# A change to a kernel

A Trainium2 kernel in raw Bass. Each change is traced through the code before it is run; then its result is given, and at the end why.

## The inputs

From the reference program:

~~~python
kernel_name = 'mk_metaformer_d1_conv_nchw128_r2_715e45'
~~~

The reference program's inputs, by name, type and shape:

~~~text
x: float32 [8, 64, 96, 96]
L0_conv_qkv_w: float32 [96, 32]
L0_conv_lepe_w: float32 [32, 1, 3, 3]
L0_conv_bias_table: float32 [49, 8]
L0_ffn_router_w: float32 [64, 8]
L0_ffn_router_b: float32 [8]
L0_ffn_expert_w: float32 [8, 64, 64]
L0_ffn_expert_b: float32 [8, 64]
~~~

## The kernel

This version passes the check below.

~~~python
from contextlib import ExitStack
import numpy as np
import concourse.bass as bass
from concourse import mybir
FP32 = mybir.dt.float32
BF16 = mybir.dt.bfloat16
ALU = mybir.AluOpType
ACT = mybir.ActivationFunctionType
AX = mybir.AxisListType
B, C, H, W = 8, 64, 96, 96
CH = C // 2
HEADS, HD = 8, 4
SP = 4
TOK = SP * SP
E = 8
ROLL = 2
STRIPS = H // SP
SPX = SP * W
WIN = W // SP
UW = 8
UNITS = WIN // UW
UPX = UW * TOK
KEYS = 4 * TOK
UK = UW * KEYS
PADW = W + 2
TSLOT = 2 * UNITS
TBLK = SPX // 128
GE = 2 * E
N_UNIT, N_STRIP, N_TILE = B * STRIPS * UNITS, B * STRIPS, B * STRIPS // 2
IMT = STRIPS // 2
LN1_EPS, LN2_EPS = 1e-6, 1e-5
POOL_TAPS = 3
LAG = dict(
    centre=0, variance=1, store_xn=2, load_strips=9, value=11, query_key=12,
    spread_k=13, turn_v=14, place_bias=15, spread_v=17, score=16, shift=17,
    turn_p=19, product=20, divide=23,
    tap_products=15, pool_taps=16, taps=19, add_taps=24,
    store_z=24, load_tile=33, y_first=37, y_second=38, tile_sum=39, tile_variance=40, router=41, logits=42,
    take_logits=43, gates=45, gap_exp=46, turn_gates=47, pair_yn=47, store_gates=48, spread_gates=49,
    expert_bias=52, products=53, experts=54, tile_out=56)
PERIOD = STRIPS * UNITS
DEPTH = LAG["tile_out"]
HEAD = -(-DEPTH // PERIOD) * PERIOD
PAIRS = E // 2
PRODUCT_AT = {(0, 1): 0, (1, 0): 1, (1, 1): 2, (2, 0): 3}
EXPERT_AT = {(0, 0): 0, (1, 0): 1, (1, 1): 2, (2, 0): 3}
class Slot:
    def __init__(self, number, turn=None):
        self.n, self.turn = number, turn
    def _item(self, lag, span, total):
        at = self.n - LAG[lag]
        if self.turn is None and not 0 <= at // span < total:
            return None
        k = at // span
        return (k if self.turn is None else self.turn * (PERIOD // span) + k), k
    def unit(self, lag):
        return self._item(lag, 1, N_UNIT)
    def strip(self, lag):
        return self._item(lag, UNITS, N_STRIP) if (self.n - LAG[lag]) % UNITS == 0 else None
    def in_strip(self, lag):
        got = self._item(lag, UNITS, N_STRIP)
        return got and (*got, (self.n - LAG[lag]) % UNITS)
    def tile(self, lag):
        return self._item(lag, TSLOT, N_TILE) if (self.n - LAG[lag]) % TSLOT == 0 else None
    def in_tile(self, lag):
        got = self._item(lag, TSLOT, N_TILE)
        return got and (*got, (self.n - LAG[lag]) % TSLOT)
    def image(self, r, per_image):
        return r // per_image if self.turn is None else self.turn + r // per_image
    def later(self, residue, least):
        assert self.turn is None or residue >= least
        return residue >= least
def strips_to(s, count):
    return min(count, N_STRIP) if s.turn is None else count
def tiles_to(s, count):
    return min(count, N_TILE) if s.turn is None else count
def units_to(s, count):
    return min(count, N_UNIT) if s.turn is None else count
def pipeline(eng, body):
    turns = (N_UNIT - HEAD) // PERIOD - 1
    for n in range(HEAD):
        body(Slot(n))
    with eng.Fori(0, turns) as turn:
        for n in range(HEAD, HEAD + PERIOD):
            body(Slot(n, turn))
    for n in range(HEAD + turns * PERIOD, N_UNIT + DEPTH + 1):
        body(Slot(n))
def _constants():
    p = np.arange(128)
    g = p // CH
    o32 = np.arange(CH)[None, :]
    same64 = (p[:, None] // C == p[None, :] // C).astype(np.float32)
    parts = {
        "ident": np.eye(128),
        "centre": np.eye(128) - same64 / C,
        "mean": same64 / C,
        "mask_q": ((p[:, None] // 16 & 1) == np.arange(2)[None, :]) * HD ** -0.5,
        "ones": (g[:, None] == o32 // 16 * 2 + o32 // 2 % 2) & (p[:, None] // TOK % 2 == o32 % 2),
        "rank": np.tile(E - np.arange(E), (128, 1)),
        "eps1": np.full((128, 1), LN1_EPS),
        "eps2": np.full((128, 1), LN2_EPS),
    }
    return {name: a.astype(np.float32) for name, a in parts.items()}
def _place(parts):
    at, cols = {}, 0
    for name, a in parts.items():
        at[name] = (cols, a.shape[1])
        cols += a.shape[1]
    return at, cols
CONSTS = _constants()
TABLE_AT, TABLE_COLS = _place({**CONSTS, "wq": CONSTS["ident"], "wk": CONSTS["ident"], "wv": CONSTS["ident"],
                               "wo": CONSTS["ident"], "taps": np.zeros((128, 9)), "bias": np.zeros((128, KEYS)),
                               "router": np.zeros((128, GE)), "router_bias": np.zeros((128, 1)),
                               "experts": np.zeros((128, E // 2 * C)), "expert_bias": np.zeros((128, 128))})
def tile_channels():
    return [half * CH + h * HEADS + c * 2 + y for c in range(4) for h in range(HD) for half in range(2) for y in range(2)]
def lay_tables(qkv_w, lepe_w, bias_table, router_w, router_b, expert_w, expert_b):
    t = np.zeros((128, TABLE_COLS), np.float32)
    def put(name, rows, col, value):
        at, n = TABLE_AT[name]
        t[:, at:at + n][rows, col] = value
    for name, a in CONSTS.items():
        put(name, slice(0, 128), slice(0, a.shape[1]), a)
    for g in range(4):
        roll, half = g // 2, g % 2
        rows = slice(g * CH, (g + 1) * CH)
        for h in range(HD):
            for m in range(HEADS):
                a, b, y = m // 4, m // 2 % 2, m % 2
                for part, name in ((0, "wq"), (1, "wk")):
                    put(name, rows, g * CH + a * 16 + h * 4 + m % 4, qkv_w[part * CH + h * HEADS + m])
                here = (h - 1) % HD if roll and a and b else h
                one = qkv_w[2 * CH + here * HEADS + m]
                put("wv", rows, g * CH + h * 8 + y * 4 + b * 2 + a, one)
                at = (a * 2 + b) * CH + roll * 16 + h * 4 + half * 2 + y
                put("wo", rows, at, one)
                put("taps", at, slice(0, 9), lepe_w[here * HEADS + m].reshape(9))
    for g in range(4):
        for a in range(2):
            for i in range(TOK):
                for m in range(4):
                    for j in range(TOK):
                        dr, dw = i // SP - j // SP + SP - 1, i % SP - j % SP + SP - 1
                        put("bias", g * CH + a * TOK + i, m * TOK + j, bias_table[dr * (2 * SP - 1) + dw, a * 4 + m])
    order = tile_channels()
    for half in range(2):
        rows = slice(half * C, (half + 1) * C)
        put("router", rows, slice(half * E, (half + 1) * E), router_w[order])
        for p in range(E // 2):
            put("experts", rows, slice(p * C, (p + 1) * C), expert_w[2 * p + half][np.ix_(order, order)])
        put("expert_bias", slice(half * E, (half + 1) * E), slice(half * C, (half + 1) * C), expert_b[:, order])
        put("router_bias", slice(half * E, (half + 1) * E), 0, router_b)
    return t
def metaformer_block(nc, x, x_tile, tables, out):
    ctx = ExitStack()
    with ctx:
        def sb(name, shape, dt=FP32):
            return ctx.enter_context(nc.sbuf_tensor(name, shape, dt))
        def sem(name):
            return ctx.enter_context(nc.semaphore(name))
        def sems(name):
            return [sem(name + "0"), sem(name + "1")]
        z = nc.dram_tensor("z", [B, 128, H * W], FP32, kind="Internal").ap()
        xn = nc.dram_tensor("xn", [B, C, H, W], FP32, kind="Internal").ap()
        gate_rows = nc.dram_tensor("gate_rows", [2, GE, SPX], FP32, kind="Internal").ap()
        table = sb("table", [128, TABLE_COLS])
        def const(name, rows=128):
            at, n = TABLE_AT[name]
            return table[0:rows, at:at + n]
        wq, wk, wv, wo, lepe_taps = const("wq"), const("wk"), const("wv"), const("wo"), const("taps")
        bias_tile = sb("bias_tile", [128, UW, KEYS])
        xa = sb("xa", [128, 2, SPX])
        xs = sb("xs", [128, 4, SPX])
        vpad = sb("vpad", [128, (H + 2) * PADW])
        sq = sb("sq", [128, 2, SPX])
        rstd = sb("rstd", [128, 2, SPX])
        k_sb = sb("k_sb", [128, 2, SPX])
        v_sb = sb("v_sb", [128, 2, SPX])
        vt = sb("vt", [128, 2, 8, WIN // 2, 4])
        qx = sb("qx", [128, 2, WIN, 2, TOK])
        kx = sb("kx", [128, 2, 4, SPX])
        vx = sb("vx", [128, 2, 32, 2, WIN // 2 * 4])
        prob = sb("prob", [128, 4, UK])
        probT = sb("probT", [128, 2, WIN, KEYS])
        row_max = sb("row_max", [128, 2, UW * 4])
        row_inv = sb("row_inv", [128, 2, SPX])
        att = sb("att", [128, 2, SPX])
        tap_sb = sb("tap_sb", [128, POOL_TAPS - 1, SPX])
        lepe_p = sb("lepe_p", [128, 2, SPX])
        lepe = sb("lepe", [128, 2, SPX])
        fin = sb("fin", [128, 2, SPX])
        xt = sb("xt", [128, 2, SPX])
        z0t = sb("z0t", [128, 2, SPX])
        z2t = sb("z2t", [128, 2, SPX])
        y = sb("y", [128, 4, SPX])
        yn = sb("yn", [128, 2, SPX])
        ysq = sb("ysq", [128, SPX])
        yrstd = sb("yrstd", [128, SPX])
        logitT = sb("logitT", [GE, SPX])
        logits = sb("logits", [128, TBLK * GE])
        gate_tmp = sb("gate_tmp", [128, 5, TBLK * GE])
        gate_vec = sb("gate_vec", [128, 6, TBLK * 2])
        gateT = sb("gateT", [GE, 2, SPX])
        gate_wide = sb("gate_wide", [128, PAIRS, 2, SPX])
        yn_pair = sb("yn_pair", [128, 2, 2, SPX])
        gx = sb("gx", [128, 2, 2, SPX])
        y_out = sb("y_out", [128, 2, SPX])
        banks = [ctx.enter_context(nc.psum_tensor(f"bank{n}", [128, 512], FP32)) for n in range(8)]
        bank_s, bank_o, bank_d, bank_p, bank_g, bank_f = banks[0:2], banks[2], banks[3], banks[4:6], banks[6], banks[7]
        table_loaded, const_made = sem("table_loaded"), sem("const_made")
        x_loaded, xn_stored, xs_loaded = sems("x_loaded"), sems("xn_stored"), sems("xs_loaded")
        xc_made, xc_saved, sq_made, var_made = sem("xc_made"), sem("xc_saved"), sem("sq_made"), sem("var_made")
        ln_made, rstd_made, xn_made = sem("ln_made"), sem("rstd_made"), sem("xn_made")
        v_made, v_saved, vo_made = sem("v_made"), sem("v_saved"), sem("vo_made")
        q_made, k_made, q_saved, k_saved = sem("q_made"), sem("k_made"), sem("q_saved"), sem("k_saved")
        v_copied, vt_made = sem("v_copied"), sem("vt_made")
        k_spread, v_spread, spread_cleared = sems("k_spread"), sems("v_spread"), sem("spread_cleared")
        banks_written, bias_made, bias_placed = sem("banks_written"), sem("bias_made"), sem("bias_placed")
        score_made, max_made, shifted = sem("score_made"), sem("max_made"), sem("shifted")
        exp_made, probT_made, pv_made = sem("exp_made"), sem("probT_made"), sem("pv_made")
        log_made, inv_made, picked = sem("log_made"), sem("inv_made"), sem("picked")
        tap_made, pool_lepe_made, lepe_step, fin_made = (
            sem("tap_made"), sem("pool_lepe_made"), sem("lepe_step"), sem("fin_made"))
        z_stored, tile_loaded, out_stored = sems("z_stored"), sems("tile_loaded"), sems("out_stored")
        y_step, y_made = sem("y_step"), sem("y_made")
        fc_made, fc_saved, fsq_made, fvar_made = sem("fc_made"), sem("fc_saved"), sem("fsq_made"), sem("fvar_made")
        fln_made, frstd_made, yn_made = sem("fln_made"), sem("frstd_made"), sem("yn_made")
        logitT_made, logitT_saved, logit_made = sem("logitT_made"), sem("logitT_saved"), sem("logit_made")
        logit_saved, gap_made, gap_exp, gate_step = (
            sem("logit_saved"), sem("gap_made"), sem("gap_exp"), sem("gate_step"))
        yn_paired = sems("yn_paired")
        gates_made, gateT_made, gateT_saved = sem("gates_made"), sem("gateT_made"), sem("gateT_saved")
        gate_stored, gate_spread = sems("gate_stored"), [sem(f"gate_spread{p}") for p in range(PAIRS)]
        gx_made, expert_made, y_out_made = sem("gx_made"), sem("expert_made"), sem("y_out_made")
        passed = sem("passed")
        def wait_alone(eng, signal, count):
            eng.wait_ge(signal, count)
            eng.sem_inc(passed, 1)
        def windows(rows):
            return rows.rearrange("p (r n w) -> p n r w", r=SP, w=SP)
        def by_window(flat):
            return flat.rearrange("p (n r w) -> p n r w", r=SP, w=SP)
        def vrows(r, dr, dw):
            at = (r % STRIPS) * (SP * PADW) + (dr + 1) * PADW
            return vpad[:, at:at + SP * PADW].rearrange("p (r w) -> p r w", w=PADW)[:, :, dw + 1:dw + 1 + W]
        def per_row(flat):
            return flat.rearrange("p (r j) -> p r j", j=TOK)
        def over_keys(vec):
            return vec.unsqueeze(2).broadcast_to([128, UW * 4, TOK])
        LOGITS_AT = SPX
        MM = nc.tensor.matmul
        N_SPREAD_CLEARED = 2
        XS_DMAS, TILE_DMAS, K_DMAS, V_DMAS, GATE_DMAS = 5, 10, 8, 16, 2
        block = ctx.enter_context(nc.Block())
        @block.sync
        def _(sp):
            sp.dma_start(table[:, :], tables).then_inc(table_loaded, 16)
            x_flat, xt_flat = x.rearrange("b c r w -> b c (r w)"), x_tile.rearrange("b c r w -> b c (r w)")
            xn_flat = xn.rearrange("b c r w -> b c (r w)")
            out_flat = out.rearrange("b c r w -> b c (r w)")
            def load_x(r, im):
                for half in range(2):
                    at = (r % IMT * (2 * SP) + half * SP) * W
                    sp.dma_start(xa[half * C:(half + 1) * C, r % 2, :],
                                 x_flat[bass.ds(im, 1)][:, :, at:at + SPX].rearrange("b c n -> c (b n)"))\
                        .then_inc(x_loaded[r % 2], 16)
            load_x(0, 0)
            def slot(s):
                ahead = s.n + 5
                if ahead % TSLOT == 0 and (s.turn is not None or ahead // TSLOT < N_TILE):
                    r = ahead // TSLOT
                    k = r if s.turn is None else s.turn * IMT + r
                    if r % IMT == 2:
                        wait_alone(sp, xn_stored[r % 2], k // 2 * 32)
                    load_x(r, s.image(r, IMT))
                if ti := s.tile("store_xn"):
                    k, r = ti
                    wait_alone(sp, xn_made, k + 1)
                    im = bass.ds(s.image(r, IMT), 1)
                    for half in range(2):
                        at = (r % IMT * (2 * SP) + half * SP) * W
                        sp.dma_start(xn_flat[im][:, :, at:at + SPX].rearrange("b c n -> c (b n)"),
                                     xa[half * C:(half + 1) * C, r % 2, :]).then_inc(xn_stored[r % 2], 16)
                if ti := s.tile("load_strips"):
                    k, r = ti
                    if r % IMT == 0:
                        wait_alone(sp, xn_stored[r % 2], (k // 2 + 1) * 32)
                    if r % IMT < IMT - 1:
                        wait_alone(sp, xn_stored[(r + 1) % 2], ((k + 1) // 2 + 1) * 32)
                    if s.later(r, 2):
                        wait_alone(sp, k_made, (k - 1) * 2)
                    im, ring, t = bass.ds(s.image(r, IMT), 1), r % 2, r % IMT
                    def put(rows, at, src_c, row, n):
                        sp.dma_start(xs[rows, 2 * ring:2 * ring + 2, :].rearrange("p a n -> p (a n)")[:, at * W:(at + n) * W],
                                     xn_flat[im][:, src_c, row * W:(row + n) * W]
                                     .rearrange("b c n -> c (b n)")).then_inc(xs_loaded[ring], 16)
                    put(slice(0, C), 0, slice(0, C), t * (2 * SP), 2 * SP)
                    for c_to, c_from, nch in ((0, ROLL, C - ROLL), (C - ROLL, 0, ROLL)):
                        rows, src = slice(C + c_to, C + c_to + nch), slice(c_from, c_from + nch)
                        put(rows, 0, src, t * (2 * SP) + ROLL, 2 * SP - ROLL)
                        put(rows, 2 * SP - ROLL, src, (t * (2 * SP) + 2 * SP) % H, ROLL)
                if st := s.strip("store_z"):
                    k, r = st
                    wait_alone(sp, fin_made, k + 1)
                    here = slice(r % STRIPS * SPX, (r % STRIPS + 1) * SPX)
                    sp.dma_start(z[bass.ds(s.image(r, STRIPS), 1)][:, :, here].rearrange("b c n -> c (b n)"),
                                 fin[:, r % 2, :]).then_inc(z_stored[r % 2], 16)
                if ti := s.tile("load_tile"):
                    k, r = ti
                    if s.turn is None:
                        last = min(2 * k + 4, N_STRIP)
                        counts = [(last + 1) // 2, last // 2]
                    else:
                        counts = [k + 2, k + 2]
                    for p in range(2):
                        wait_alone(sp, z_stored[p], counts[p] * 16)
                    if s.later(r, 2):
                        wait_alone(sp, y_made, k - 1)
                    t = (r + 1) % IMT
                    im = bass.ds(s.image(r, IMT), 1)
                    z_of = z[im].rearrange("b (c l q) n -> l b c q n", c=4, l=2)
                    def put_x(half):
                        at = (t * (2 * SP) + half * SP) * W
                        sp.dma_start(xt[half * C:(half + 1) * C, r % 2, :], xt_flat[im][:, :, at:at + SPX]
                                     .rearrange("b c n -> c (b n)")).then_inc(tile_loaded[r % 2], 16)
                    def put_z(dst, half, roll, c_to, c_from, n, at, row, rows):
                        part = half * C + c_to * TOK
                        sp.dma_start(dst[part:part + n * TOK, r % 2, at * W:(at + rows) * W],
                                     z_of[roll][:, c_from:c_from + n, :, row * W:(row + rows) * W]
                                     .rearrange("b c q n -> c q (b n)")).then_inc(tile_loaded[r % 2], 16)
                    def put_rolled(half, at, row, rows):
                        put_z(z2t, half, 1, 1, 0, 3, at, row, rows)
                        put_z(z2t, half, 1, 0, 3, 1, at, row, rows)
                    for half in range(2):
                        put_x(half)
                        put_z(z0t, half, 0, 0, 0, 4, 0, t * (2 * SP) + half * SP, SP)
                    put_rolled(0, 0, (t * (2 * SP) + H - ROLL) % H, ROLL)
                    put_rolled(0, ROLL, t * (2 * SP), SP - ROLL)
                    put_rolled(1, 0, t * (2 * SP) + SP - ROLL, SP)
                if ti := s.tile("store_gates"):
                    k, r = ti
                    wait_alone(sp, gateT_saved, k + 1)
                    if s.later(r, 2):
                        for p in range(PAIRS):
                            wait_alone(sp, gate_spread[p], (k - 1) * (GATE_DMAS * 16))
                    sp.dma_start(gate_rows[r % 2], gateT[:, r % 2, :]).then_inc(gate_stored[r % 2], 16)
                if (ti := s.in_tile("spread_gates")) and ti[2] < PAIRS:
                    k, r, p = ti
                    if p == 0:
                        wait_alone(sp, gate_stored[r % 2], (k // 2 + 1) * 16)
                    if s.later(r, 1):
                        wait_alone(sp, gx_made, (k - 1) * PAIRS + p + 1)
                    by_expert = gate_rows[r % 2].rearrange("(f p e) n -> e p f n", f=2, e=2)
                    for odd in range(2):
                        sp.dma_start(gate_wide[odd * C:(odd + 1) * C, p, :, :],
                                     by_expert[odd, p].unsqueeze(0).broadcast_to([C, 2, SPX]))\
                            .then_inc(gate_spread[p], 16)
                if ti := s.tile("tile_out"):
                    k, r = ti
                    wait_alone(sp, y_out_made, k + 1)
                    t = (r + 1) % IMT
                    im = bass.ds(s.image(r, IMT), 1)
                    for half in range(2):
                        sp.dma_start(out_flat[im][:, :, (t * (2 * SP) + half * SP) * W:(t * (2 * SP) + half * SP + SP) * W]
                                     .rearrange("b c n -> c (b n)"), y_out[half * C:(half + 1) * C, r % 2, :])\
                            .then_inc(out_stored[r % 2], 16)
            pipeline(sp, slot)
            for p in range(2):
                sp.wait_ge(out_stored[p], N_TILE // 2 * 32)
        @block.gpsimd
        def _(pool):
            G = nc.gpsimd
            G.memset(kx[:, :, :, :].rearrange("p a c n -> p (a c n)"), 0.0).then_inc(spread_cleared, 1)
            G.memset(vx[:, :, :, :, :].rearrange("p a c b n -> p (a c b n)"), 0.0).then_inc(spread_cleared, 1)
            pool.wait_ge(spread_cleared, N_SPREAD_CLEARED)
            def slot(s):
                if st := s.strip("spread_k"):
                    k, r = st
                    wait_alone(pool, k_saved, k + 1)
                    if s.later(r, 2):
                        wait_alone(pool, score_made, (k - 1) * UNITS)
                    for m in range(4):
                        for at, to in ((0, C), (C, 0)):
                            pool.dma_start(kx[to + m:to + C:4, r % 2, m, :], k_sb[at + m:at + C:4, r % 2, :])\
                                .then_inc(k_spread[r % 2], 16)
                if st := s.strip("spread_v"):
                    k, r = st
                    wait_alone(pool, vt_made, k + 1)
                    if s.later(r, 2):
                        wait_alone(pool, pv_made, (k - 1) * UNITS)
                    for g in range(4):
                        for x in range(2):
                            for odd in range(2):
                                to, at = g * CH + x * TOK, g * CH + odd * TOK
                                col = g // 2 * 16 + g % 2 * 2 + x
                                pool.dma_start(vx[to:to + TOK, r % 2, col:col + 13:4, odd, :],
                                               vt[at:at + TOK, r % 2, x::2, :, :].rearrange("p h n k -> p h (n k)"))\
                                    .then_inc(v_spread[r % 2], 16)
                if ti := s.tile("pair_yn"):
                    k, r = ti
                    wait_alone(pool, yn_made, k + 1)
                    if s.later(r, 2):
                        wait_alone(pool, gx_made, (k - 1) * PAIRS)
                    for half in range(2):
                        for to in range(2):
                            pool.dma_start(yn_pair[to * C:(to + 1) * C, r % 2, half, :],
                                           yn[half * C:(half + 1) * C, r % 2, :]).then_inc(yn_paired[r % 2], 16)
                if st := s.in_strip("pool_taps"):
                    k, kr, j = st
                    if j:
                        pool.wait_ge(tap_made, k * POOL_TAPS + (j + 1))
                        if j > 1:
                            pool.wait_ge(pool_lepe_made, k * (POOL_TAPS - 1) + (j - 1))
                        G.tensor_tensor(lepe_p[:, kr % 2, :], lepe_p[:, kr % 2, :], tap_sb[:, j - 1, :],
                                        ALU.add).then_inc(pool_lepe_made, 1)
            pipeline(pool, slot)
        @block.tensor
        def _(pe):
            pe.wait_ge(table_loaded, 16)
            for p in range(2):
                MM(bank_s[p][:, :], const("ident"), table[:, 0:UK], start=True, stop=True).then_inc(banks_written, 1)
            def slot(s):
                ex = s.in_tile("experts")
                def expert(place):
                    p = ex and EXPERT_AT.get((ex[2], place))
                    if p is None:
                        return
                    k, r, _ = ex
                    pe.wait_ge(gx_made, k * PAIRS + (p + 1))
                    for half in range(2):
                        last = MM(bank_f[half * C:(half + 1) * C, 0:SPX], const("experts")[:, p * C:(p + 1) * C], gx[:, p % 2, half, :],
                                  start=False, stop=(p == PAIRS - 1), skip_group_check=True)
                    last.then_inc(expert_made, 1)
                if u := s.unit("score"):
                    n, r = u
                    k, kr, j = s.in_strip("score")
                    if j == 0:
                        pe.wait_ge(k_spread[kr % 2], (k // 2 + 1) * (K_DMAS * 16))
                        pe.wait_ge(q_saved, (k + 1) * 2)
                    wait_alone(pe, bias_placed, n + 1)
                    for w in range(UW):
                        win = j * UW + w
                        for g in range(4):
                            at = slice(g * CH, g * CH + CH)
                            last = MM(bank_s[r % 2][at, w * KEYS:(w + 1) * KEYS],
                                      qx[at, kr % 2, win, :, :].rearrange("p a i -> p (a i)"),
                                      kx[at, kr % 2, :, win * TOK:(win + 1) * TOK],
                                      start=False, stop=(w == UW - 1), skip_group_check=True)
                    last.then_inc(score_made, 1)
                if ti := s.tile("turn_gates"):
                    k, r = ti
                    pe.wait_ge(gates_made, k + 1)
                    for blk in range(TBLK):
                        last = nc.tensor.transpose(bank_g[0:GE, blk * 128:(blk + 1) * 128],
                                                   gate_tmp[:, 4, blk * GE:(blk + 1) * GE], const("ident"))
                    last.then_inc(gateT_made, 1)
                expert(0)
                if ti := s.tile("variance"):
                    k, r = ti
                    pe.wait_ge(sq_made, k + 1)
                    if s.later(r, 2):
                        pe.wait_ge(k_saved, 2 * k - 3)
                    MM(bank_p[1][:, 0:SPX], const("mean"), sq[:, r % 2, :], start=True, stop=True).then_inc(var_made, 1)
                if st := s.strip("value"):
                    k, r = st
                    pe.wait_ge(xs_loaded[r // 2 % 2], (k // 4 + 1) * (XS_DMAS * 16))
                    if r % 2:
                        pe.wait_ge(sq_made, tiles_to(s, (k - 1) // 2 + 3))
                    if ti := s.tile("router"):
                        pe.wait_ge(fln_made, ti[0] + 1)
                    MM(bank_p[0][:, 0:SPX], wv, xs[:, r % 4, :], start=True, stop=True).then_inc(v_made, 1)
                    if r % 2:
                        pe.wait_ge(ln_made, tiles_to(s, (k - 1) // 2 + 3))
                    MM(bank_p[1][:, 0:SPX], wo, xs[:, r % 4, :], start=True, stop=True).then_inc(vo_made, 1)
                if st := s.strip("query_key"):
                    k, r = st
                    if ti := s.tile("logits"):
                        pe.wait_ge(logitT_saved, ti[0] + 1)
                    pe.wait_ge(v_saved, k + 1)
                    wait_alone(pe, v_copied, k + 1)
                    for g in range(4):
                        at, to = slice(g * CH, g * CH + CH), slice((g + 2) % 4 * CH, (g + 2) % 4 * CH + CH)
                        q_last = MM(bank_p[0][at, 0:SPX], wq[at, at], xs[at, r % 4, :], start=True, stop=True)
                        k_last = MM(bank_p[1][to, 0:SPX], wk[at, at], xs[at, r % 4, :], start=True, stop=True)
                    q_last.then_inc(q_made, 1)
                    k_last.then_inc(k_made, 1)
                expert(1)
                if ti := s.tile("logits"):
                    k, r = ti
                    if s.later(r, 1):
                        pe.wait_ge(gateT_saved, k)
                    wait_alone(pe, logitT_saved, k + 1)
                    for blk in range(TBLK):
                        last = nc.tensor.transpose(bank_g[:, LOGITS_AT + blk * GE:LOGITS_AT + (blk + 1) * GE],
                                                   logitT[:, blk * 128:(blk + 1) * 128], const("ident", GE)[:, 0:GE])
                    last.then_inc(logit_made, 1)
                if u := s.unit("product"):
                    n, r = u
                    k, kr, j = s.in_strip("product")
                    pe.wait_ge(probT_made, n + 1)
                    if j == 0:
                        pe.wait_ge(v_spread[kr % 2], (k // 2 + 1) * (V_DMAS * 16))
                        if s.later(kr, 1):
                            pe.wait_ge(picked, k)
                            pe.wait_ge(log_made, k)
                    for w in range(UW):
                        at = (j * UW + w)
                        for c in range(4):
                            ba = c % 2 * 2 + c // 2
                            last = MM(bank_o[32 * c:32 * c + 32, at * TOK:(at + 1) * TOK],
                                      vx[:, kr % 2, :, at % 2, at // 2 * 4 + ba],
                                      probT[:, kr % 2, at, ba * TOK:(ba + 1) * TOK], start=True, stop=True)
                    if j == UNITS - 1:
                        for c in range(4):
                            ba = c % 2 * 2 + c // 2
                            last = MM(bank_d[32 * c:32 * c + 32, 0:SPX], const("ones"),
                                      probT[:, kr % 2, :, ba * TOK:(ba + 1) * TOK], start=True, stop=True)
                    last.then_inc(pv_made, 1)
                if ti := s.tile("centre"):
                    k, r = ti
                    pe.wait_ge(x_loaded[r % 2], (k // 2 + 1) * 32)
                    if s.later(r, 2):
                        pe.wait_ge(q_saved, (2 * k - 3) * 2)
                    MM(bank_p[0][:, 0:SPX], const("centre"), xa[:, r % 2, :], start=True, stop=True).then_inc(xc_made, 1)
                if ti := s.tile("tile_sum"):
                    k, r = ti
                    pe.wait_ge(y_made, k + 1)
                    pe.wait_ge(k_saved, strips_to(s, 2 * k + 10))
                    MM(bank_p[1][:, 0:SPX], const("centre"), y[:, r % 4, :], start=True, stop=True).then_inc(fc_made, 1)
                if ti := s.tile("tile_variance"):
                    k, r = ti
                    pe.wait_ge(fsq_made, k + 1)
                    pe.wait_ge(q_saved, strips_to(s, 2 * k + 10) * 2)
                    MM(bank_p[0][:, 0:SPX], const("mean"), ysq[:, :], start=True, stop=True).then_inc(fvar_made, 1)
                if ti := s.tile("router"):
                    k, r = ti
                    pe.wait_ge(yn_made, k + 1)
                    pe.wait_ge(v_saved, strips_to(s, 2 * k + 11))
                    MM(bank_p[1][0:GE, 0:SPX], const("router"), yn[:, r % 2, :], start=True, stop=True)\
                        .then_inc(logitT_made, 1)
                if ti := s.tile("expert_bias"):
                    k, r = ti
                    if s.later(r, 1):
                        pe.wait_ge(y_out_made, k)
                    wait_alone(pe, gateT_saved, k + 1)
                    MM(bank_f[:, 0:SPX], const("expert_bias", GE), gateT[:, r % 2, :], start=True, stop=True)
            pipeline(pe, slot)
        @block.scalar
        def _(act):
            S = nc.scalar
            S.preload_act_table_set("natural_log_exp_and_others")
            act.wait_ge(table_loaded, 16)
            act.wait_ge(banks_written, 2)
            S.activation(bias_tile[:, :, :], const("bias").unsqueeze(1).broadcast_to([128, UW, KEYS]),
                         ACT.Copy).then_inc(bias_made, 1)
            act.wait_ge(bias_made, 1)
            act.wait_ge(const_made, 1)
            def slot(s):
                if ti := s.tile("gap_exp"):
                    act.wait_ge(gap_made, ti[0] + 1)
                    S.activation(gate_vec[:, 2, :], gate_vec[:, 2, :], ACT.Exp).then_inc(gap_exp, 1)
                if st := s.strip("divide"):
                    k, r = st
                    act.wait_ge(pv_made, (k + 1) * UNITS)
                    if s.later(r, 2):
                        act.wait_ge(picked, k - 1)
                    S.activation(row_inv[:, r % 2, :], bank_d[:, 0:SPX], ACT.Ln).then_inc(log_made, 1)
                    act.wait_ge(log_made, k + 1)
                    S.activation(row_inv[:, r % 2, :], row_inv[:, r % 2, :], ACT.Exp, scale=-1.0).then_inc(inv_made, 1)
                if ti := s.tile("turn_gates"):
                    k, r = ti
                    act.wait_ge(gateT_made, k + 1)
                    if s.later(r, 2):
                        act.wait_ge(expert_made, (k - 1) * PAIRS)
                    S.activation(gateT[:, r % 2, :], bank_g[0:GE, 0:SPX], ACT.Copy).then_inc(gateT_saved, 1)
                if ti := s.tile("variance"):
                    k, r = ti
                    act.wait_ge(var_made, k + 1)
                    S.activation(rstd[:, r % 2, :], bank_p[1][:, 0:SPX], ACT.Ln, bias=const("eps1")).then_inc(ln_made, 1)
                    act.wait_ge(ln_made, k + 1)
                    S.activation(rstd[:, r % 2, :], rstd[:, r % 2, :], ACT.Exp, scale=-0.5).then_inc(rstd_made, 1)
                if st := s.strip("value"):
                    k, r = st
                    act.wait_ge(v_made, k + 1)
                    if s.later(r, 2):
                        act.wait_ge(vt_made, k - 1)
                    S.activation(by_window(v_sb[:, r % 2, :]), windows(bank_p[0][:, 0:SPX]), ACT.Copy).then_inc(v_copied, 1)
                    act.wait_ge(vo_made, k + 1)
                    S.activation(vrows(r, 0, 0), bank_p[1][:, 0:SPX].rearrange("p (r w) -> p r w", w=W),
                                 ACT.Copy).then_inc(v_saved, 1)
                if u := s.unit("shift"):
                    n, r = u
                    act.wait_ge(shifted, n + 1)
                    S.activation(prob[:, r % 4, :], prob[:, r % 4, :], ACT.Exp).then_inc(exp_made, 1)
                if u := s.unit("place_bias"):
                    n, r = u
                    if s.later(r, 2):
                        act.wait_ge(shifted, n - 1)
                    S.activation(bank_s[r % 2][:, :], bias_tile[:, :, :].rearrange("p n k -> p (n k)"),
                                 ACT.Copy).then_inc(bias_placed, 1)
                if st := s.strip("query_key"):
                    k, r = st
                    if s.later(r, 2):
                        act.wait_ge(score_made, (k - 1) * UNITS)
                    act.wait_ge(q_made, k + 1)
                    for a in range(2):
                        S.activation(qx[:, r % 2, :, a, :].rearrange("p n (r w) -> p n r w", w=SP),
                                     windows(bank_p[0][:, 0:SPX]), ACT.Copy,
                                     scale=const("mask_q")[:, a:a + 1]).then_inc(q_saved, 1)
                if st := s.strip("query_key"):
                    k, r = st
                    act.wait_ge(k_made, k + 1)
                    if s.later(r, 2):
                        act.wait_ge(k_spread[r % 2], k // 2 * (K_DMAS * 16))
                    S.activation(by_window(k_sb[:, r % 2, :]), windows(bank_p[1][:, 0:SPX]),
                                 ACT.Copy).then_inc(k_saved, 1)
                if ti := s.tile("centre"):
                    k, r = ti
                    act.wait_ge(xc_made, k + 1)
                    S.activation(xa[:, r % 2, :], bank_p[0][:, 0:SPX], ACT.Copy).then_inc(xc_saved, 1)
                    S.activation(sq[:, r % 2, :], bank_p[0][:, 0:SPX], ACT.Square).then_inc(sq_made, 1)
                if st := s.in_strip("tap_products"):
                    k, r, j = st
                    if j == 0 and s.later(r, 2):
                        act.wait_ge(lepe_step, (k - 2) * (9 - POOL_TAPS) + 1)
                    elif j and r:
                        act.wait_ge(pool_lepe_made, (k - 1) * (POOL_TAPS - 1) + j)
                    product = tap_sb[:, j - 1, :] if j else lepe_p[:, r % 2, :]
                    S.activation(product.rearrange("p (r w) -> p r w", w=W), vrows(r, -1, j - 1), ACT.Copy,
                                 scale=lepe_taps[:, j:j + 1]).then_inc(tap_made, 1)
                if ti := s.tile("tile_sum"):
                    k, r = ti
                    act.wait_ge(fc_made, k + 1)
                    if s.later(r, 2):
                        act.wait_ge(yn_paired[r % 2], k // 2 * 64)
                    S.activation(yn[:, r % 2, :], bank_p[1][:, 0:SPX], ACT.Copy).then_inc(fc_saved, 1)
                    S.activation(ysq[:, :], bank_p[1][:, 0:SPX], ACT.Square).then_inc(fsq_made, 1)
                if ti := s.tile("tile_variance"):
                    k, r = ti
                    act.wait_ge(fvar_made, k + 1)
                    S.activation(yrstd[:, :], bank_p[0][:, 0:SPX], ACT.Ln, bias=const("eps2")).then_inc(fln_made, 1)
                    act.wait_ge(fln_made, k + 1)
                    S.activation(yrstd[:, :], yrstd[:, :], ACT.Exp, scale=-0.5).then_inc(frstd_made, 1)
                if ti := s.tile("router"):
                    k, r = ti
                    act.wait_ge(logitT_made, k + 1)
                    S.activation(logitT[:, :], bank_p[1][0:GE, 0:SPX], ACT.Identity,
                                 bias=const("router_bias", GE)).then_inc(logitT_saved, 1)
            pipeline(act, slot)
        @block.vector
        def _(dve):
            V = nc.vector
            V.memset(vpad[:, :], 0.0).then_inc(const_made, 1)
            dve.wait_ge(table_loaded, 16)
            GT = TBLK * 2
            def per_e(v):
                return v.rearrange("p (t e) -> p t e", e=E)
            def wide(vec):
                return vec.unsqueeze(2).broadcast_to([128, GT, E])
            rank = const("rank").unsqueeze(1).broadcast_to([128, GT, E])
            one1, one2, tmp, rest2, gates = (gate_tmp[:, k, :] for k in range(5))
            best1, best2, gap, vec, total, inv = (gate_vec[:, k, :] for k in range(6))
            GATE_SPLIT, GATE_STEPS = 12, 17
            def gate_step_of(s, k, r, at):
                if at == 0:
                    dve.wait_ge(logit_saved, k + 1)
                elif at == GATE_SPLIT:
                    dve.wait_ge(gap_exp, k + 1)
                else:
                    dve.wait_ge(gate_step, k * (GATE_STEPS - 2) + (at if at < GATE_SPLIT else at - 1))
                if at == 14 and s.later(r, 1):
                    dve.wait_ge(gateT_made, k)
                best, src, hot = (best1, logits[:, :], one1) if at < 6 else (best2, rest2, one2)
                choice = at if at < 5 else at - 6
                if choice == 0:
                    done = V.tensor_reduce(best, per_e(src), AX.X, ALU.max)
                elif choice == 1:
                    done = V.tensor_tensor(per_e(tmp), per_e(src), wide(best), ALU.is_equal)
                elif choice == 2:
                    done = V.tensor_tensor(per_e(tmp), per_e(tmp), rank, ALU.mult)
                elif choice == 3:
                    done = V.tensor_reduce(vec, per_e(tmp), AX.X, ALU.max)
                elif choice == 4:
                    done = V.tensor_tensor(per_e(hot), per_e(tmp), wide(vec), ALU.is_equal)
                elif at == 5:
                    done = V.scalar_tensor_tensor(rest2, one1, -3.0e38, logits[:, :], ALU.mult, ALU.add)
                elif at == 11:
                    done = V.tensor_tensor(gap, best2, best1, ALU.subtract)
                elif at == 12:
                    done = V.tensor_scalar(total, gap, 1.0, None, ALU.add)
                elif at == 13:
                    done = V.reciprocal(inv, total)
                elif at == 14:
                    done = V.tensor_tensor(per_e(gates), per_e(one2), wide(gap), ALU.mult)
                elif at == 15:
                    done = V.tensor_tensor(gates, gates, one1, ALU.add)
                else:
                    done = V.tensor_tensor(per_e(gates), per_e(gates), wide(inv), ALU.mult)
                done.then_inc(gap_made if at == 11 else gates_made if at == 16 else gate_step, 1)
            def slot(s):
                working = s.in_tile("gates")
                def gate_work(*steps):
                    if working and working[2] < 2:
                        for at in range(*steps[working[2]]):
                            gate_step_of(s, working[0], working[1], at)
                ex = s.in_tile("products")
                def gate_product(place):
                    p = ex and PRODUCT_AT.get((ex[2], place))
                    if p is None:
                        return
                    k, r, _ = ex
                    dve.wait_ge(gate_spread[p], (k + 1) * (GATE_DMAS * 16))
                    if p == 0:
                        dve.wait_ge(yn_paired[r % 2], (k // 2 + 1) * 64)
                    if r * PAIRS + p >= 2:
                        dve.wait_ge(expert_made, k * PAIRS + p - 1)
                    V.tensor_tensor(gx[:, p % 2, :, :], gate_wide[:, p, :, :], yn_pair[:, r % 2, :, :], ALU.mult)\
                        .then_inc(gx_made, 1)
                def tap(k, r, j):
                    acc = lepe[:, r % 2, :].rearrange("p (r w) -> p r w", w=W)
                    first = lepe_p[:, r % 2, :].rearrange("p (r w) -> p r w", w=W)
                    if j == 0:
                        dve.wait_ge(v_saved, strips_to(s, k + 2))
                        dve.wait_ge(pool_lepe_made, (k + 1) * (POOL_TAPS - 1))
                    else:
                        dve.wait_ge(lepe_step, k * (9 - POOL_TAPS) + j)
                    t = POOL_TAPS + j
                    V.scalar_tensor_tensor(acc, vrows(r, t // 3 - 1, t % 3 - 1), lepe_taps[:, t:t + 1],
                                           first if j == 0 else acc, ALU.mult, ALU.add).then_inc(lepe_step, 1)
                shift = s.unit("shift")
                if shift:
                    n, r = shift
                    dve.wait_ge(score_made, n + 1)
                    V.tensor_reduce(row_max[:, r % 2, :], per_row(bank_s[r % 2][:, :]), AX.X, ALU.max).then_inc(max_made, 1)
                gate_work((0, 1), (0, 0))
                if shift:
                    n, r = shift
                    dve.wait_ge(max_made, n + 1)
                    V.tensor_tensor(per_row(prob[:, r % 4, :]), per_row(bank_s[r % 2][:, :]),
                                    over_keys(row_max[:, r % 2, :]), ALU.subtract).then_inc(shifted, 1)
                gate_work((1, 2), (12, 13))
                gate_product(0)
                if yt := s.tile("tile_out"):
                    k, r = yt
                    dve.wait_ge(expert_made, (k + 1) * PAIRS)
                    if s.later(r, 2):
                        dve.wait_ge(out_stored[r % 2], k // 2 * 32)
                    V.tensor_tensor(y_out[:, r % 2, :], bank_f[:, 0:SPX], y[:, r % 4, :], ALU.add).then_inc(y_out_made, 1)
                if st := s.strip("divide"):
                    k, r = st
                    dve.wait_ge(inv_made, k + 1)
                    V.tensor_tensor(att[:, r % 2, :], bank_o[:, 0:SPX], row_inv[:, r % 2, :], ALU.mult).then_inc(picked, 1)
                gate_work((2, 3), (13, 14))
                if st := s.strip("turn_v"):
                    k, r = st
                    dve.wait_ge(v_copied, k + 1)
                    if s.later(r, 2):
                        dve.wait_ge(v_spread[r % 2], k // 2 * (V_DMAS * 16))
                    V.transpose(vt[:, r % 2, :, :, :].rearrange("p q n k -> p n q k"), v_sb[:, r % 2, :]).then_inc(vt_made, 1)
                if yt := s.tile("y_first"):
                    k, r = yt
                    dve.wait_ge(tile_loaded[r % 2], (k // 2 + 1) * (TILE_DMAS * 16))
                    if s.later(r, 4):
                        dve.wait_ge(y_out_made, k - 3)
                    V.tensor_tensor(y[:, r % 4, :], xt[:, r % 2, :], z0t[:, r % 2, :], ALU.add).then_inc(y_step, 1)
                if yt := s.tile("router"):
                    k, r = yt
                    dve.wait_ge(frstd_made, k + 1)
                    V.tensor_tensor(yn[:, r % 2, :], yn[:, r % 2, :], yrstd[:, :], ALU.mult).then_inc(yn_made, 1)
                if ti := s.tile("take_logits"):
                    k, r = ti
                    dve.wait_ge(logit_made, k + 1)
                    V.tensor_copy(logits[:, :], bank_g[:, LOGITS_AT:LOGITS_AT + TBLK * GE]).then_inc(logit_saved, 1)
                gate_work((3, 4), (14, 15))
                if yt := s.tile("y_second"):
                    k, r = yt
                    dve.wait_ge(y_step, k + 1)
                    V.tensor_tensor(y[:, r % 4, :], y[:, r % 4, :], z2t[:, r % 2, :], ALU.add).then_inc(y_made, 1)
                if st := s.strip("add_taps"):
                    k, r = st
                    if s.later(r, 2):
                        dve.wait_ge(z_stored[r % 2], k // 2 * 16)
                    dve.wait_ge(lepe_step, (k + 1) * (9 - POOL_TAPS))
                    dve.wait_ge(picked, k + 1)
                    V.tensor_tensor(windows(fin[:, r % 2, :]), by_window(att[:, r % 2, :]),
                                    windows(lepe[:, r % 2, :]), ALU.add).then_inc(fin_made, 1)
                gate_work((4, 6), (15, 16))
                gate_product(1)
                taps = s.in_strip("taps")
                if taps:
                    tap(taps[0], taps[1], 2 * taps[2])
                gate_work((6, 8), (16, 17))
                if u := s.unit("turn_p"):
                    n, r = u
                    k, kr, j = s.in_strip("turn_p")
                    dve.wait_ge(exp_made, n + 1)
                    if j == 0 and s.later(kr, 2):
                        dve.wait_ge(pv_made, (k - 1) * UNITS)
                    V.transpose(probT[:, kr % 2, j * UW:(j + 1) * UW, :].rearrange("p n k -> p (n k)"),
                                prob[:, r % 4, :]).then_inc(probT_made, 1)
                gate_work((8, 10), (0, 0))
                if taps:
                    tap(taps[0], taps[1], 2 * taps[2] + 1)
                if ti := s.tile("variance"):
                    k, r = ti
                    dve.wait_ge(rstd_made, k + 1)
                    V.tensor_tensor(xa[:, r % 2, :], xa[:, r % 2, :], rstd[:, r % 2, :], ALU.mult).then_inc(xn_made, 1)
                gate_work((10, 12), (0, 0))
            pipeline(dve, slot)
def kernel(**inputs):
    import numpy as _np
    import concourse.bacc as _bacc
    from concourse import mybir as _mybir
    from concourse.bass_utils import run_bass_kernel_spmd as _run
    nc = _bacc.Bacc("TRN2", target_bir_lowering=False, num_devices=1)
    order = tile_channels()
    x = _np.asarray(inputs["x"])
    arrays = {
        "in_x": _np.ascontiguousarray(x),
        "in_x_tile": _np.ascontiguousarray(x[:, order]),
        "in_tables": lay_tables(*(_np.asarray(inputs[name]) for name in (
            "L0_conv_qkv_w", "L0_conv_lepe_w", "L0_conv_bias_table", "L0_ffn_router_w", "L0_ffn_router_b",
            "L0_ffn_expert_w", "L0_ffn_expert_b"))),
    }
    args = [nc.dram_tensor(name, a.shape, _mybir.dt.from_np(a.dtype), kind="ExternalInput").ap()
            for name, a in arrays.items()]
    args.append(nc.dram_tensor("out_y", (B, C, H, W), _mybir.dt.float32, kind="ExternalOutput").ap())
    metaformer_block(nc, *args)
    r = _run(nc, [arrays], core_ids=[0])
    back = _np.argsort(order)
    return _np.ascontiguousarray(r.results[0]["out_y"][:, back])
~~~

## The check

Each version is built for the chip and then run in the instruction-level simulator with its race detector on. The run must end, and the outputs must be finite and agree with the reference within bounds. A version can fail by a data race, a semaphore race, a deadlock, NaN or inf, wrong values, a read of memory that it has not written, or a refusal by the build. The simulator fills memory that was never written with NaN and refuses most reads of bytes that still belong to an earlier tile. The race detector takes semaphore waits and drains, with what follows from them, as order. Queue order serves between TensorE's matmuls and transposes, except in the row-tile case below; on another engine it does not order a compute instruction's write after an earlier compute instruction's read, whatever the distance. It also counts as data races, when nothing orders them, two engines on one PSUM bank and 32-partition quadrant, reads included; two matmuls from different row tiles of one tiling mode into one bank and quadrant; and two Pool instructions in which different Q7 cores both read or both write the same 16 partitions, the cores being counted from each operand's start partition. A wait on an engine's compute instruction covers its earlier compute instructions. Most reads of SBUF or PSUM bytes last written under another tensor's name are refused, padding included.

## Change 1, to the kernel above

~~~diff
--- before.py
+++ after.py
@@ -299,6 +299,24 @@
                         rows, src = slice(C + c_to, C + c_to + nch), slice(c_from, c_from + nch)
                         put(rows, 0, src, t * (2 * SP) + ROLL, 2 * SP - ROLL)
                         put(rows, 2 * SP - ROLL, src, (t * (2 * SP) + 2 * SP) % H, ROLL)
+                if ti := s.tile("store_gates"):
+                    k, r = ti
+                    wait_alone(sp, gateT_saved, k + 1)
+                    if s.later(r, 2):
+                        for p in range(PAIRS):
+                            wait_alone(sp, gate_spread[p], (k - 1) * (GATE_DMAS * 16))
+                    sp.dma_start(gate_rows[r % 2], gateT[:, r % 2, :]).then_inc(gate_stored[r % 2], 16)
+                if (ti := s.in_tile("spread_gates")) and ti[2] < PAIRS:
+                    k, r, p = ti
+                    if p == 0:
+                        wait_alone(sp, gate_stored[r % 2], (k // 2 + 1) * 16)
+                    if s.later(r, 1):
+                        wait_alone(sp, gx_made, (k - 1) * PAIRS + p + 1)
+                    by_expert = gate_rows[r % 2].rearrange("(f p e) n -> e p f n", f=2, e=2)
+                    for odd in range(2):
+                        sp.dma_start(gate_wide[odd * C:(odd + 1) * C, p, :, :],
+                                     by_expert[odd, p].unsqueeze(0).broadcast_to([C, 2, SPX]))\
+                            .then_inc(gate_spread[p], 16)
                 if st := s.strip("store_z"):
                     k, r = st
                     wait_alone(sp, fin_made, k + 1)
@@ -307,13 +325,8 @@
                                  fin[:, r % 2, :]).then_inc(z_stored[r % 2], 16)
                 if ti := s.tile("load_tile"):
                     k, r = ti
-                    if s.turn is None:
-                        last = min(2 * k + 4, N_STRIP)
-                        counts = [(last + 1) // 2, last // 2]
-                    else:
-                        counts = [k + 2, k + 2]
-                    for p in range(2):
-                        wait_alone(sp, z_stored[p], counts[p] * 16)
+                    wait_alone(sp, z_stored[0], (k + 2 if r % IMT < IMT - 1 else k + 1) * 16)
+                    wait_alone(sp, z_stored[1], (k + 1) * 16)
                     if s.later(r, 2):
                         wait_alone(sp, y_made, k - 1)
                     t = (r + 1) % IMT
@@ -337,24 +350,6 @@
                     put_rolled(0, 0, (t * (2 * SP) + H - ROLL) % H, ROLL)
                     put_rolled(0, ROLL, t * (2 * SP), SP - ROLL)
                     put_rolled(1, 0, t * (2 * SP) + SP - ROLL, SP)
-                if ti := s.tile("store_gates"):
-                    k, r = ti
-                    wait_alone(sp, gateT_saved, k + 1)
-                    if s.later(r, 2):
-                        for p in range(PAIRS):
-                            wait_alone(sp, gate_spread[p], (k - 1) * (GATE_DMAS * 16))
-                    sp.dma_start(gate_rows[r % 2], gateT[:, r % 2, :]).then_inc(gate_stored[r % 2], 16)
-                if (ti := s.in_tile("spread_gates")) and ti[2] < PAIRS:
-                    k, r, p = ti
-                    if p == 0:
-                        wait_alone(sp, gate_stored[r % 2], (k // 2 + 1) * 16)
-                    if s.later(r, 1):
-                        wait_alone(sp, gx_made, (k - 1) * PAIRS + p + 1)
-                    by_expert = gate_rows[r % 2].rearrange("(f p e) n -> e p f n", f=2, e=2)
-                    for odd in range(2):
-                        sp.dma_start(gate_wide[odd * C:(odd + 1) * C, p, :, :],
-                                     by_expert[odd, p].unsqueeze(0).broadcast_to([C, 2, SPX]))\
-                            .then_inc(gate_spread[p], 16)
                 if ti := s.tile("tile_out"):
                     k, r = ti
                     wait_alone(sp, y_out_made, k + 1)
~~~

### Trace

1. Hunks in order.
 - Hunk 1 inserts `store_gates` and `spread_gates` in the sync slot between `load_strips` and `store_z`. It touches `gate_rows`, `gateT`, `gate_wide`, `gateT_saved`, `gate_spread`, `gate_stored` and `gx_made`.
 - Hunk 2 replaces the counts in `load_tile`: `z_stored[0]` is awaited at `(k + 2 if r % IMT < IMT - 1 else k + 1) * 16`, and `z_stored[1]` at `(k + 1) * 16`.
 - Hunk 3 removes the gate blocks from their old place after `load_tile`. Their text and waits are unchanged.

2. The constants are UNITS = 24/8 = 3, TSLOT = 6, STRIPS = 24, IMT = 12, N_STRIP = 192 and N_TILE = 96. `store_z` of strip j sits in slot 3j+24, `load_tile` of tile k in 6k+33, `store_gates` in 6k+48, and `spread_gates` in 6k+49+p for p = 0..3.

3. Can the moved gate waits close a cycle, now that they stand before `store_z`? `gateT_saved >= k+1` comes from ACT slot 6k+47, one slot earlier. `gate_spread[p] >= (k-1)*32` asks for tiles up to k-2, issued by slot 6k+40. `gate_stored` was issued at 6k+48. `gx_made >= (k-1)*4+p+1` is product p of tile k-1, in DVE slots 6k+47, 6k+48, 6k+48 and 6k+49, against sync slots 6k+49 to 6k+52. Every producer lies in an earlier slot. The same-slot `store_z` feeds `add_taps` only two strips later and tile loads that reach DVE at lag 37. No cycle arises.

4. Does the move lose a memory order? Each gate DMA still carries its own waits: `gateT` is read after `gateT_saved`, and `gate_wide[p]` is rewritten after the `gx_made` of the previous tile. No gate buffer is shared with `fin`, `z` or the tile buffers. The move closes here.

5. Which strips of `z` does tile k read? `t = (r + 1) % IMT`. `put_z(z0t, half, ..., t * (2 * SP) + half * SP, SP)` reads rows 8t..8t+3 and 8t+4..8t+7, which are strips 2t and 2t+1. `put_rolled(0, 0, (t * (2 * SP) + H - ROLL) % H, ROLL)` reads strip 2t-1, or strip 23 for t = 0. `put_rolled(1, 0, t * (2 * SP) + SP - ROLL, SP)` reads rows 8t+2..8t+5, strips 2t and 2t+1. For r % 12 < 11 the global strips are 2k+1, 2k+2 and 2k+3.

6. Even strips: `z_stored[0] >= (k+2)*16` covers strips 0..2k+2. For k = 0 that is 32, so strips 0 and 2. At k = 11, t = 0, the tile reads strips 23, 0 and 1. `z_stored[0] >= 12*16` covers even strips to 22, and `z_stored[1] >= 12*16` covers odd strips to 23. The last tile, k = 95, awaits 96*16 on each, which the 96 stores per parity can supply. The image-end case holds.

7. Odd strips in the other tiles: `z_stored[1] >= (k+1)*16` covers only 1..2k+1. For k = 0 it is 16, so strip 1 only, while the tile reads rows 12..15, strip 3. For k = 20 (t = 9) it covers strips to 41, while strip 43 is read. The removed lines gave k+2 here.

8. Is strip 2k+3 ordered by something else? Its store is in slot 3(2k+3)+24 = 6k+33, the same slot as the load and just ahead of it on the sync queue. `fin_made` was awaited before the store, but that only says its source was ready. The other users of `z_stored` are the DVE `add_taps` waits, and the one naming strip 2k+3 belongs to strip 2k+5, in slot 6k+39. `y_made >= k-1` concerns older tiles. The even semaphore reports strip 2k+2, whose store was issued earlier. The Trainium skill's DMA page says two DMAs on one engine or queue are not ordered for a read after a write, and that the completion semaphore must be awaited. No line orders the read after the write.

9. Could the odd wait be met by mixed increments, strip 2k+3's DMA filling in for strip 2k+1's? DVE awaits `z_stored[1] >= (2k+3)//2*16 = (k+1)*16` before it makes `fin` for strip 2k+3, and sync awaits that `fin_made` before the store. Strip 2k+1 has therefore landed before the next increments begin. This is no semaphore race.

10. Weighing: the gate move is harmless. The shortened odd wait leaves the DRAM write of `z` strip 2k+3 unordered with the reads filling `z0t` and `z2t`, first at tile 0 with strip 3 in slot 33, and again in 11 of every 12 tiles. Stale or unwritten `z` data could follow, but the unordered pair exists on every schedule and ranks first. The forecast is a data race on `z`.

Verdict before the run: it fails with a data race (chance of passing: 4 in 100).

### Result

The version failed with a data race.

~~~text
RaceCondition: Single-core race (core 0)
READ(z) without proper synchronization with prior op WRITE(z) that updates z_stored1 to 32, but this READ only waited on z_stored1 >= 16. Both are SDMA packets (numbered per (queue, engine) ring, over the whole run, in the order their producers registered them): prior is packets on HWDGE queue of SP (qSPDynamicHW) engines 0,1,2,3,4,5,6,7,8,9,10,11,12,13,14,15 (#55 on engine 0); current is packets on HWDGE queue of SP (qSPDynamicHW) engines 0,1,2,3 (#59 on engine 0): the two DMAs spray these bytes over their engines differently (or the simulator does not know which engine moves which byte of on [cut]
Prior Instruction I-147 :  SP DMACopy out=[dt.float32@z_set+1152:[[9216, 128], [1, 384]]] in=[dt.float32@fin_set+384:[[768, 128], [1, 384]]] queue=qSPDynamicHW mode=Copy oob_is_err=True cce_op=AluOpType.bypass single_packet=False ant_dge_precooked=True  update:S[z_stored1]+=16
Current Instruction I-155 :  SP DMACopy out=[dt.float32@z0t_set+49152:[[768, 64], [1, 1], [1, 384]]] in=[dt.float32@z_set+1152:[[294912, 4], [9216, 16], [1, 384]]] queue=qSPDynamicHW mode=Copy oob_is_err=True cce_op=AluOpType.bypass single_packet=False ant_dge_precooked=False  update:S[tile_loaded0]+=16
~~~

## Trying a fix

Steps 7 and 8 found this. The message, cut in its engine clause, shows tile 0: `z_set+1152` is 3*384, strip 3. Its WRITE I-147 takes `z_stored1` to 32; READ I-155 waited for 16 and fills `z0t` from partition 64 (49152/768).

~~~diff
--- before.py
+++ after.py
@@ -327,5 +327,5 @@
                     k, r = ti
                     wait_alone(sp, z_stored[0], (k + 2 if r % IMT < IMT - 1 else k + 1) * 16)
-                    wait_alone(sp, z_stored[1], (k + 1) * 16)
+                    wait_alone(sp, z_stored[1], (k + 2 if r % IMT < IMT - 1 else k + 1) * 16)
                     if s.later(r, 2):
                         wait_alone(sp, y_made, k - 1)
~~~

Tile 0 now awaits 32, and every tile with `r % IMT < IMT - 1` covers odd strips through 2k+3, including the `z2t` reads. At an image end k+1 reaches strip 2k+1, the last one read; tile 95 asks for 96*16, which exists. Strip 2k+3's store precedes the wait on sync and its `fin_made` comes from DVE, so no cycle appears. Later increments follow the DVE waits on `z_stored`. A fault hidden in the gate move is a small risk. Chance of passing: 94 in 100.

The patched version passed the check.

The run confirms that k+2 on `z_stored[1]` cures the fault; the patched version was not run on a chip. It counts odd strips only up to the last one that the tile reads. It gives up the shortened odd wait in 11 of every 12 tiles. The image-end k+1 and the gate move stay, though no run tested either alone.

## Why change 1 failed

The Trainium skill's DMA page gives the deciding rule: neither one queue nor one engine orders a read after an earlier DMA's write, and only the full completion count shows that the data has landed. Before the change the removed `counts` gave k+2 on the odd parity and protected the read of strip 2k+3.

A chip is exposed too: the skill page says such a read can see stale data. How often it would happen is not run.

The trace in hindsight. The forecast before the run was right. Step 7 decided it, and step 8 completed it by finding no other order between the store and the load.

Steps 5, 7 and 8 hold. The patched version keeps the moved gate blocks and the k+1 counts at the image end, which bears out steps 3, 4 and 6 as far as the check goes. The stale or unwritten `z` data of step 10 is a consequence of the same race, and no run showed it.

To carry over. When a change trims a semaphore count before a DMA that reads what earlier DMAs wrote, list the pieces each read touches and match every one to the count of the semaphore that its write raises, unless another wait orders it, since an earlier store on the same queue does not order a later read.
